# A change to a kernel

A Trainium2 kernel in Tile for eight cores. Each change is traced through the code before it is run; then its result is given, and at the end why.

## The inputs

From the reference program:

~~~python
kernel_name = 'mk_recurrent_d1_jaxref_r4_32292f'
~~~

The reference program's inputs, by name, type and shape, before any split over the cores:

~~~text
L0_attn_x: bfloat16 [1, 4096, 256]
L0_attn_ln_gamma: bfloat16 [256]
L0_attn_ln_beta: bfloat16 [256]
L0_attn_W_up: bfloat16 [256, 256]
L0_attn_b_up: bfloat16 [256]
L0_attn_conv_w: bfloat16 [128, 1, 3]
L0_attn_conv_b: bfloat16 [128]
L0_attn_W_delta: bfloat16 [128, 128]
L0_attn_b_delta: bfloat16 [128]
L0_attn_W_B: bfloat16 [128, 64]
L0_attn_W_C: bfloat16 [128, 64]
L0_attn_A_log: bfloat16 [128, 64]
L0_attn_D: bfloat16 [128]
L0_attn_W_down: bfloat16 [128, 256]
L0_attn_b_down: bfloat16 [256]
L0_ffn_gate: bfloat16 [256, 8]
L0_ffn_experts_w1: bfloat16 [8, 256, 1024]
L0_ffn_experts_w2: bfloat16 [8, 1024, 256]
L0_ffn_experts_w3: bfloat16 [8, 256, 1024]
~~~

## The kernel

This version passes the check below.

~~~python
import numpy as np
import ml_dtypes
from contextlib import ExitStack
from concourse import mybir, bass
F = mybir.dt.float32
B = mybir.dt.bfloat16
U32 = mybir.dt.uint32
A = mybir.ActivationFunctionType
O = mybir.AluOpType
ET = mybir.EngineType
G = [list(range(8))]
CAP = 160
NE = 8
BF = ml_dtypes.bfloat16
EPS = 1e-5
def input_shard_spec():
    return {"L0_attn_A_log": (("core_a", "core_b", "hbm"), None)}
def _consts():
    ident = np.eye(128)
    tri = (np.arange(128)[:, None] < np.arange(128)[None, :]).astype(np.float64)
    ones = np.ones((128, 128))
    sely = np.zeros((128, 8, 16))
    selb = np.zeros((64, 8, 128))
    for j in range(8):
        for dd in range(2):
            sely[dd * 64:(dd + 1) * 64, j, 2 * j + dd] = 1
            for q in range(4):
                selb[q * 16 + 2 * j + dd, j, dd * 64:(dd + 1) * 64] = 1
    iota = np.broadcast_to(np.arange(CAP), (128, CAP))
    c = np.concatenate([ident, tri, ones, sely.reshape(128, -1), iota], axis=1)
    return c.astype(BF), selb.reshape(64, -1).astype(BF)
def kernel(tc, ins, outs):
    nc = tc.nc
    x = ins["L0_attn_x"]
    cb_np, selb_np = _consts()
    cb_d = nc.inline_tensor(cb_np, name="cbf")
    selb_d = nc.inline_tensor(selb_np, name="selbd")
    slot = np.stack([np.arange(128), 128 + np.arange(128) % 32], axis=1)
    fconst = np.concatenate(
        [np.eye(128), np.broadcast_to(np.arange(8), (128, 8)), slot], axis=1
    ).astype(np.float32)
    cf_d = nc.inline_tensor(fconst, name="cf32")
    mask_np = np.ones((8, 128), np.float32)
    mask_np[0] = 0
    mask_d = nc.inline_tensor(mask_np, name="hmask")
    with ExitStack() as st:
        cp = st.enter_context(tc.sbuf_pool(name="cp", bufs=1))
        wp = st.enter_context(tc.sbuf_pool(name="wp", bufs=3))
        xp = st.enter_context(tc.sbuf_pool(name="xp", bufs=1))
        fst = ExitStack()
        st1 = ExitStack()
        tp = fst.enter_context(tc.sbuf_pool(name="tp", bufs=1))
        ps = st.enter_context(tc.psum_pool(name="ps", bufs=1))
        dp = st.enter_context(tc.tile_pool(name="dr", bufs=1, space=bass.MemoryType.DRAM))
        st.enter_context(tc.manual_schedule(engines={ET.Activation, ET.SP, ET.Pool, ET.DVE, ET.PE}))
        nc.scalar.preload_act_table_set("natural_log_exp_and_others")
        def bank2(name):
            return ps.tile([128, 2, 512], F, name=name, tag="Gp", bufs=3)
        pid = nc.sync.partition_id()
        xt = cp.tile([128, 6, 256], B, name="xt")
        nc.vector.memset(xt[:, 1, :], 0.0)
        nc.vector.memset(xt[:, 5, :], 0.0)
        xr = x[0].rearrange("(p r q) h -> r q p h", p=4, r=8, q=128)
        xq = x[0].rearrange("(t q) h -> t q h", q=128)
        xh = x[0, 7 * 128:31 * 128].rearrange("(p r q) h -> r p q h", p=3, r=8, q=128)
        nc.sync.dma_start(out=xt[:, 0, :], in_=xr[bass.ds(pid, 1), :, 0, :].rearrange("o q h -> (o q) h"))
        nc.sync.dma_start(out=xt[0:2, 1, :], in_=xq[bass.ds((pid + 31) % 32, 1), 126:128, :].rearrange("o q h -> (o q) h"))
        nc.sync.dma_start(out=xt[:, 2:5, :], in_=xr[bass.ds(pid, 1), :, 1:4, :].rearrange("o q p h -> (o q) p h"))
        for p in range(3):
            nc.sync.dma_start(out=xt[2 * p:2 * p + 2, 5, :], in_=xh[bass.ds(pid, 1), p, 126:128, :].rearrange("o q h -> (o q) h"))
        hm = cp.tile([128, 1], F, name="hm")
        nc.sync.dma_start(out=hm[:], in_=mask_d[bass.ds(pid, 1), :].rearrange("o q -> q o"))
        wup = tp.tile([128, 2, 256], B, name="wup")
        nc.scalar.dma_start(out=wup[:], in_=ins["L0_attn_W_up"].rearrange("(k p) d -> p k d", p=128))
        gam = cp.tile([128, 2], B, name="gam")
        bet = cp.tile([128, 2], B, name="bet")
        bup = cp.tile([128, 2], B, name="bup")
        nc.scalar.dma_start(out=gam[:], in_=ins["L0_attn_ln_gamma"].rearrange("(k p) -> p k", p=128))
        cf = cp.tile([128, 138], F, name="cf")
        nc.scalar.dma_start(out=cf[:], in_=cf_d[:, :])
        identf = cf[:, 0:128]
        iota8 = cf[:, 128:136]
        slotid = cf[:, 136:138]
        vec = cp.tile([128, 6], B, name="vec")
        nc.gpsimd.dma_start(out=bup[:], in_=ins["L0_attn_b_up"].rearrange("(k p) -> p k", p=128))
        nc.gpsimd.dma_start(out=bet[:], in_=ins["L0_attn_ln_beta"].rearrange("(k p) -> p k", p=128))
        nc.gpsimd.dma_start(out=vec[:, 0:3], in_=ins["L0_attn_conv_w"].rearrange("d o k -> d (o k)"))
        for i, nm in enumerate(("L0_attn_conv_b", "L0_attn_b_delta", "L0_attn_D")):
            nc.gpsimd.dma_start(out=vec[:, 3 + i:4 + i], in_=ins[nm].rearrange("(p o) -> p o", o=1))
        wdl = cp.tile([128, 128], B, name="wdl")
        nc.gpsimd.dma_start(out=wdl[:], in_=ins["L0_attn_W_delta"][:, :])
        wb2 = cp.tile([128, 2, 64], B, name="wb2")
        wc2 = cp.tile([128, 2, 64], B, name="wc2")
        nc.gpsimd.dma_start(out=wb2[:, 0, :], in_=ins["L0_attn_W_B"][:, :])
        nc.gpsimd.dma_start(out=wc2[:, 0, :], in_=ins["L0_attn_W_C"][:, :])
        selbt = cp.tile([64, 8, 128], B, name="selbt")
        nc.sync.dma_start(out=selbt[:], in_=selb_d[:, :].rearrange("p (j c) -> p j c", j=8))
        cb = cp.tile([128, 3 * 128 + 128 + CAP], B, name="cb")
        nc.sync.dma_start(out=cb[:], in_=cb_d[:, :])
        ident = cb[:, 0:128]
        tri = cb[:, 128:256]
        ones = cb[:, 256:384]
        sely = cb[:, 384:512].rearrange("p (j c) -> p j c", j=8)
        iota = cb[:, 512:512 + CAP]
        gtb = cp.tile([128, 2, 8], B, name="gtb")
        nc.sync.dma_start(out=gtb[:], in_=ins["L0_ffn_gate"].rearrange("(k p) e -> p k e", p=128))
        alog = tp.tile([8, 128], B, name="alog")
        nc.sync.dma_start(out=alog[:], in_=ins["L0_attn_A_log"].rearrange("(j dd) n -> j (dd n)", dd=2))
        w1t, w3t, w2t = {}, {}, {}
        def load_13(e):
            w1t[e] = wp.tile([128, 2, 1024], B, name="w1", tag="w1")
            w3t[e] = wp.tile([128, 2, 1024], B, name="w3", tag="w3")
            nc.sync.dma_start(out=w1t[e][:], in_=ins["L0_ffn_experts_w1"][e].rearrange("(k p) i -> p k i", p=128))
            nc.sync.dma_start(out=w3t[e][:], in_=ins["L0_ffn_experts_w3"][e].rearrange("(k p) i -> p k i", p=128))
        def load_2(e):
            w2t[e] = wp.tile([128, 8, 256], B, name="w2", tag="w2")
            nc.sync.dma_start(out=w2t[e][:], in_=ins["L0_ffn_experts_w2"][e].rearrange("(c p) h -> p c h", p=128))
        def load_w(e):
            if e < NE:
                load_13(e)
                load_2(e)
        eps = cp.tile([128, 2], F, name="eps")
        nc.vector.memset(eps[:, 0:1], EPS)
        nc.vector.memset(eps[:, 1:2], EPS * EPS)
        for h in (wb2, wc2):
            nc.gpsimd.tensor_copy(out=h[:, 1, :], in_=h[:, 0, :])
        st6 = cp.tile([128, 6, 6], F, name="st6")
        mv = cp.tile([128, 6, 2], F, name="mv")
        lnw = cp.tile([128, 6], F, name="lnw")
        rs12 = cp.tile([128, 6], F, name="rs12")
        yn = tp.tile([128, 6, 256], F, name="yn")
        def ln(s0, s1):
            for t in range(s0, s1):
                nc.vector.bn_stats(out=st6[:, t, :], in_=xt[:, t, :])
            for t in range(s0, s1):
                nc.vector.bn_aggr(out=mv[:, t, :], in_=st6[:, t, :])
        def ln_act(s0, s1):
            sl = slice(s0, s1)
            nc.scalar.activation(out=lnw[:, sl], in_=mv[:, sl, 1], func=A.Ln, bias=eps[:, 1:2], scale=1.0 + EPS)
            nc.scalar.activation(out=rs12[:, sl], in_=lnw[:, sl], func=A.Exp, scale=-0.5)
        nb12 = cp.tile([128, 6], F, name="nb12")
        nb1 = cp.tile([128, 6], F, name="nb1")
        def ln_pool(s0, s1):
            sl = slice(s0, s1)
            nc.vector.scalar_tensor_tensor(out=nb12[:, sl], in0=mv[:, sl, 0], scalar=-1.0, in1=rs12[:, sl], op0=O.mult, op1=O.mult)
            for t in range(s0, s1):
                nc.gpsimd.tensor_scalar(out=yn[:, t, :], in0=xt[:, t, :], scalar1=rs12[:, t:t + 1], scalar2=nb12[:, t:t + 1], op0=O.mult, op1=O.add)
        def ln_norm(s0, s1, eng):
            for t in range(s0, s1):
                eng.tensor_scalar(out=yn[:, t, :], in0=xt[:, t, :], scalar1=mv[:, t, 0:1], scalar2=rs12[:, t:t + 1], op0=O.subtract, op1=O.mult)
        ln(0, 1)
        ln_act(0, 1)
        ln(1, 2)
        ln_act(1, 2)
        gamf = cp.tile([128, 2], F, name="gamf")
        nc.vector.tensor_copy(out=gamf[:], in_=gam[:])
        wupg = cp.tile([128, 2, 256], B, name="wupg")
        ln_norm(0, 1, nc.vector)
        ln_norm(1, 2, nc.vector)
        for k in range(2):
            nc.vector.tensor_scalar(out=wupg[:, k, :], in0=wup[:, k, :], scalar1=gamf[:, k:k + 1], scalar2=None, op0=O.mult)
        pm = ps.tile([128, 2], F, name="pm", tag="M")
        for c in range(2):
            for k in range(2):
                nc.tensor.matmul(pm[:, c:c + 1], lhsT=wup[:, k, c * 128:(c + 1) * 128], rhs=bet[:, k:k + 1], start=k == 0, stop=k == 1)
        bias_up = cp.tile([128, 2], F, name="bias_up")
        vf = cp.tile([128, 6], F, name="vf")
        kc = cp.tile([128, 3], F, name="kc")
        def prep():
            nc.vector.tensor_tensor(out=bias_up[:], in0=pm[:], in1=bup[:], op=O.add)
            nc.vector.tensor_copy(out=vf[:], in_=vec[:])
            nc.vector.tensor_reduce(out=kc[:, 0:1], in_=vf[:, 0:3], op=O.add, axis=mybir.AxisListType.X)
            nc.vector.scalar_tensor_tensor(out=kc[:, 2:3], in0=hm[:], scalar=-1.0, in1=bias_up[:, 0:1], op0=O.add, op1=O.mult)
            nc.vector.scalar_tensor_tensor(out=kc[:, 1:2], in0=kc[:, 0:1], scalar=bias_up[:, 0:1], in1=vf[:, 3:4], op0=O.mult, op1=O.add)
        yn32 = tp.tile([128, 2, 4, 128], F, name="yn32")
        ub = cp.tile([128, 4, 128], B, name="ub")
        yb, dlt, dud, dlt_c, dud_c = {}, [], [], {}, {}
        B2 = [cp.tile([128, 8, 128], B, name=f"B2_{p}") for p in range(4)]
        C2 = [cp.tile([128, 8, 128], B, name=f"C2_{p}") for p in range(4)]
        fr = {}
        ylo = tp.tile([128, 2, 4, 128], B, name="ylo")
        def front_up(g, p0, n, slots, hs):
            y2 = [bank2("yT")[:, 0, :], ps.tile([128, 512], F, name="yT1", tag="Y")]
            yT = [y2[k][:, 0:130 * n].rearrange("p (a b) -> p a b", a=n) for k in range(2)]
            for k in range(2):
                for i, s in enumerate(slots):
                    nc.tensor.transpose(yT[k][:, i, 2:130], yn[:, s, k * 128:(k + 1) * 128], identf)
                nc.tensor.transpose(yT[k][:, :, 0:2], yn[0:2 * n, hs, k * 128:(k + 1) * 128], identf[0:2 * n, 0:2 * n])
            ynb = cp.tile([128, 2, n, 130], B, name=f"ynb{g}")
            yb[g] = ynb
            nc.vector.tensor_copy(out=ynb[:, 0], in_=yT[0])
            nc.scalar.activation(out=ynb[:, 1], in_=yT[1], func=A.Copy)
            fr[g, 5] = yT
        def front_y32(g, p0, n, ks=(0, 1)):
            yT = fr[g, 5]
            for k in ks:
                nc.scalar.activation(out=yn32[:, k, p0:p0 + n], in_=yT[k][:, :, 2:130], func=A.Copy)
        def front_lo(g, p0, n):
            nc.gpsimd.tensor_tensor(out=ylo[:, :, p0:p0 + n], in0=yn32[:, :, p0:p0 + n], in1=yb[g][:, :, :, 2:130], op=O.subtract)
        def front_conv(g, p0, n):
            ynb = yb[g]
            lp = bank2("lp")[:, 0, 0:130 * n].rearrange("p (a b) -> p a b", a=n)
            for k in range(2):
                nc.tensor.matmul(lp, lhsT=wupg[:, k, 0:128], rhs=ynb[:, k], start=k == 0, stop=k == 1)
            fr[g, 3] = lp
        def front_conv2(g, p0, n):
            lp = fr[g, 3]
            c1 = tp.tile([128, n, 128], F, name=f"c1{g}")
            fr[g, 4] = c1
            if g == 1:
                nc.scalar.activation(out=c1[:], in_=lp[:, :, 2:130], func=A.Identity, scale=vf[:, 2:3], bias=kc[:, 1:2])
        def front_conv3(g, p0, n):
            lp = fr[g, 3]
            c1 = fr[g, 4]
            if g == 0:
                nc.vector.tensor_scalar(out=c1[:], in0=lp[:, :, 2:130], scalar1=vf[:, 2:3], scalar2=kc[:, 1:2], op0=O.mult, op1=O.add)
                nc.vector.tensor_scalar(out=lp[:, 0, 0:2], in0=lp[:, 0, 0:2], scalar1=hm[:], scalar2=kc[:, 2:3], op0=O.mult, op1=O.add)
            front_conv3a(g)
            front_conv3b(g, p0, n)
        def front_conv3a(g):
            lp, c1 = fr[g, 3], fr[g, 4]
            nc.vector.scalar_tensor_tensor(out=c1[:], in0=lp[:, :, 1:129], scalar=vf[:, 1:2], in1=c1[:], op0=O.mult, op1=O.add)
        def front_conv3b(g, p0, n):
            lp, c1 = fr[g, 3], fr[g, 4]
            nc.vector.scalar_tensor_tensor(out=c1[:], in0=lp[:, :, 0:128], scalar=vf[:, 0:1], in1=c1[:], op0=O.mult, op1=O.add)
            eu = tp.tile([128, n, 128], F, name=f"eu{g}")
            nc.vector.tensor_scalar(out=eu[:], in0=c1[:], scalar1=-80.0, scalar2=None, op0=O.max)
            fr[g, 0] = (c1, eu)
        def front_eu(g, p0, n):
            c1, eu = fr[g, 0]
            nc.scalar.activation(out=eu[:], in_=eu[:], func=A.Exp, scale=-1.0)
            nc.scalar.activation(out=eu[:], in_=eu[:], func=A.Ln, bias=1.0)
            nc.scalar.activation(out=eu[:], in_=eu[:], func=A.Exp, scale=-1.0)
        def front_u(g, p0, n):
            c1, eu = fr[g, 0]
            u = ub[:, p0:p0 + n, :]
            nc.vector.tensor_tensor(out=u, in0=c1[:], in1=eu[:], op=O.mult)
        def front_delta(g, p0, n):
            u = ub[:, p0:p0 + n, :]
            z2 = bank2("zb")
            z3 = bank2("zc")
            zd, bps = (z2[:, k, 0:128 * n].rearrange("p (a b) -> p a b", a=n) for k in range(2))
            cps = z3[:, 0, 0:128 * n].rearrange("p (a b) -> p a b", a=n)
            nc.tensor.matmul(zd, lhsT=wdl[:], rhs=u, start=True, stop=True)
            nc.tensor.matmul(bps, lhsT=wb2[:].rearrange("p a b -> p (a b)"), rhs=u, start=True, stop=True)
            nc.tensor.matmul(cps, lhsT=wc2[:].rearrange("p a b -> p (a b)"), rhs=u, start=True, stop=True)
            fr[g, 2] = (zd, bps, cps)
        def front_delta2(g, p0, n):
            front_delta2a(g, p0, n)
            front_delta2b(g, p0, n)
        def front_delta2a(g, p0, n):
            u = ub[:, p0:p0 + n, :]
            zd, bps, cps = fr[g, 2]
            az = tp.tile([128, n, 128], F, name=f"az{g}")
            nc.scalar.activation(out=az[:], in_=zd, func=A.Abs, bias=vf[:, 4:5])
            nc.scalar.activation(out=az[:], in_=az[:], func=A.Exp, scale=-1.0)
            nc.scalar.activation(out=az[:], in_=az[:], func=A.Ln, bias=1.0)
            dlf = tp.tile([128, n, 128], F, name=f"dlf{g}")
            b2l = tp.tile([128, n, 128], B, name=f"b2l{g}")
            if g == 1:
                nc.scalar.activation(out=dlf[:], in_=zd, func=A.Relu, bias=vf[:, 4:5])
                nc.scalar.activation(out=b2l[:], in_=bps, func=A.Copy)
            else:
                nc.vector.tensor_scalar(out=dlf[:], in0=zd, scalar1=vf[:, 4:5], scalar2=0.0, op0=O.add, op1=O.max)
                nc.vector.tensor_copy(out=b2l[:], in_=bps)
            c2l = tp.tile([128, n, 128], B, name=f"c2l{g}")
            nc.scalar.activation(out=c2l[:], in_=cps, func=A.Copy)
            fr[g, 6] = (u, az, dlf, b2l, c2l)
        def front_delta2b(g, p0, n):
            u, az, dlf, b2l, c2l = fr[g, 6]
            nc.vector.tensor_tensor(out=dlf[:], in0=dlf[:], in1=az[:], op=O.add)
            dul = tp.tile([128, n, 128], B, name=f"dul{g}")
            nc.vector.tensor_tensor(out=dul[:], in0=dlf[:], in1=u, op=O.mult)
            hl = tp.tile([128, 2, n, 128], B, name=f"hl{g}")
            nc.vector.tensor_copy(out=hl[:, 0], in_=dlf[:])
            nc.vector.tensor_tensor(out=hl[:, 1], in0=dlf[:], in1=hl[:, 0], op=O.subtract)
            fr[g, 1] = (b2l, c2l, dul, hl)
        exd = {}
        dus = tp.tile([16, 1, 8, 128], B, name="dus")
        for g, (p0, n) in enumerate(((0, 1), (1, 3))):
            exd[g] = (cp.tile([64, n, 8, 128], B, name=f"dlt{g}"), dp.tile([16, n, 8, 128], B, name=f"dud{g}"))
            for i in range(n):
                dlt_c[p0 + i] = (exd[g][0], i)
                dud_c[p0 + i] = (exd[g][1], i)
        def ex_outs(g, p0, n):
            return ([dus[:]] if g == 0 else []) + [exd[g][0][:], exd[g][1][:]] + [B2[p][:] for p in range(p0, p0 + n)] + [C2[p][:] for p in range(p0, p0 + n)]
        def ex_send(cc, g, p0, n):
            dl_t, du_t = exd[g]
            b2l, c2l, dul, hl = fr[g, 1]
            pat = "R (S a) q c -> S a q R c"
            S = cc.sems
            i1 = 0
            ib, ic = [], []
            def bB(i):
                ib.append(cc.remote_dma_broadcast_einops(B2[p0 + i][:], b2l[:, i], remote_sem=S[2 + 2 * i], repeat="R p c -> S p R c"))
            def bC(i):
                ic.append(cc.remote_dma_broadcast_einops(C2[p0 + i][:], c2l[:, i], remote_sem=S[3 + 2 * i], repeat="R p c -> S p R c"))
            if g == 0:
                bB(0)
            for q in range(4):
                i1 += cc.remote_dma_broadcast_einops(dl_t[16 * q:16 * q + 16], hl[:, q % 2], remote_sem=S[1], rearrange=pat)
            if g == 0:
                i2 = cc.remote_dma_broadcast_einops(dus[:], dul[:], remote_sem=S[4], rearrange=pat)
            i0 = cc.remote_dma_broadcast_einops(du_t[:], dul[:], remote_sem=S[0], rearrange=pat)
            if g == 0:
                bC(0)
            else:
                for i in range(n):
                    bB(i)
                    bC(i)
            cc.wait_inc(S[0], i0, acquire=[du_t[:]])
            cc.wait_inc(S[1], i1, acquire=[dl_t[:]])
            if g == 0:
                cc.wait_inc(S[4], i2, acquire=[dus[:]])
            for i in range(n):
                cc.wait_inc(S[2 + 2 * i], ib[i], acquire=[B2[p0 + i][:]])
                cc.wait_inc(S[3 + 2 * i], ic[i], acquire=[C2[p0 + i][:]])
        lnv = cp.tile([128, 6], F, name="lnv")
        rstd1 = cp.tile([128, 6], F, name="rstd1")
        std2 = cp.tile([128, 6], F, name="std2")
        xnb = cp.tile([128, 4, 256], B, name="xnb")
        with tc.collective(replica_groups=G, shared_outs=ex_outs(0, 0, 1), sems=5) as cc:
            front_up(0, 0, 1, [0], 1)
            prep()
            ln(2, 3)
            front_conv(0, 0, 1)
            front_conv2(0, 0, 1)
            front_y32(0, 0, 1)
            front_conv3(0, 0, 1)
            front_eu(0, 0, 1)
            ln(3, 6)
            ln_act(2, 6)
            front_u(0, 0, 1)
            ln_pool(2, 6)
            front_delta(0, 0, 1)
            front_delta2(0, 0, 1)
            nc.scalar.activation(out=lnv[:], in_=mv[:, :, 1], func=A.Ln, bias=eps[:, 0:1])
            nc.scalar.activation(out=rstd1[:], in_=lnv[:], func=A.Exp, scale=-0.5)
            nc.scalar.activation(out=std2[:], in_=lnw[:], func=A.Exp, scale=0.5)
            nc.vector.scalar_tensor_tensor(out=nb1[:], in0=mv[:, :, 0], scalar=-1.0, in1=rstd1[:], op0=O.mult, op1=O.mult)
            nc.vector.tensor_tensor(out=std2[:], in0=std2[:], in1=rstd1[:], op=O.mult)
            ex_send(cc, 0, 0, 1)
        pa = ps.tile([128, 8], B, name="pa", tag="M")
        nc.tensor.transpose(pa[:, 0:8], alog[:], ident[0:8, 0:8])
        aneg = cp.tile([128, 8], F, name="aneg")
        nc.scalar.activation(out=aneg[:], in_=pa[:], func=A.Exp)
        nc.vector.tensor_scalar(out=aneg[:], in0=aneg[:], scalar1=-1.0, scalar2=None, op0=O.mult)
        last = cp.tile([128, 8], F, name="last")
        dub, dAs, ypsd, bs = {}, {}, {}, {}
        def load_du(p, q):
            du_t, i = dud_c[p]
            t = xp.tile([128, 2, 1024], B, name="dub", tag="dub", bufs=4)
            dub[p, q] = t
            for dd in range(2):
                src = du_t[:].rearrange("(j dd) q r c -> dd q j (r c)", dd=2)[dd:dd + 1, i, 2 * q:2 * q + 2, :]
                nc.sync.dma_start(out=t[64 * dd:64 * dd + 64], in_=src.broadcast_to((64, 2, 1024)))
        def ex(s):
            p, j = divmod(s, 8)
            dl_t, i = dlt_c[p]
            dA = xp.tile([128, 1024], F, name="dA", tag="dA", bufs=7)
            dAs[s] = dA
            dl = bank2("dl")
            for hh in range(2):
                nc.tensor.matmul(dl[:, hh, :], lhsT=selbt[32 * hh:32 * hh + 32, j, :], rhs=dl_t[32 * hh:32 * hh + 32, i, 4 * hh:4 * hh + 4, :],
                                 start=True, stop=True, tile_position=(32 * hh, 0))
            nc.scalar.activation(out=dA[:], in_=dl[:].rearrange("p a b -> p (a b)"), func=A.Exp, scale=aneg[:, j:j + 1])
        def bstep(s):
            p, j = divmod(s, 8)
            b = xp.tile([128, 1024], B, name="b", tag="b", bufs=4)
            bs[s] = b
            if s < 1:
                t = bank2("dup")
                for hh in range(2):
                    nc.tensor.matmul(t[:, hh, :], lhsT=selbt[0:16, j, :], rhs=dus[:, 0, 4 * hh:4 * hh + 4, :], start=True, stop=True)
                for hh in range(2):
                    nc.vector.tensor_tensor(out=b[:, 512 * hh:512 * hh + 512], in0=B2[p][:, 4 * hh:4 * hh + 4].rearrange("p a b -> p (a b)"), in1=t[:, hh, :], op=O.mult)
                return
            nc.gpsimd.tensor_tensor(out=b[:], in0=B2[p][:].rearrange("p a b -> p (a b)"), in1=dub[p, j // 2][:, j % 2, :], op=O.mult)
        hs, chs = {}, {}
        PCH = (1, 2, 4, 5, 6, 8, 10, 11, 12, 14, 16, 17, 18, 20, 22, 25, 28, 29, 30)
        def hstep(s):
            p, j = divmod(s, 8)
            h = xp.tile([128, 1024], B, name="h", tag="h", bufs=3)
            hs[s] = h
            nc.vector.tensor_tensor_scan(out=h[:], data0=dAs[s][:], data1=bs[s][:], initial=0.0 if p == 0 else last[:, j:j + 1], op0=O.mult, op1=O.add)
        def chstep(s):
            p, j = divmod(s, 8)
            h = hs[s]
            if p < 3:
                nc.scalar.activation(out=last[:, j:j + 1], in_=h[:, 1023:1024], func=A.Copy)
            ch = xp.tile([128, 1024], B, name="ch", tag="ch", bufs=3)
            chs[s] = ch
            eng = nc.gpsimd if s in PCH else nc.vector
            eng.tensor_tensor(out=ch[:], in0=C2[p][:].rearrange("p a b -> p (a b)"), in1=h[:], op=O.mult)
        def ystep(s):
            p, j = divmod(s, 8)
            if j == 0:
                t = [ps.tile([128, 512], F, name="yps", tag="M" if p % 2 else "Y", bufs=1)]
                ypsd[p] = t * 2 if p < 3 else t + [ps.tile([128, 512], F, name="yps", tag="Y", bufs=1)]
            for hh in range(2):
                nc.tensor.matmul(ypsd[p][hh][32 * hh:32 * hh + 16, :], lhsT=sely[:, j, :], rhs=chs[s][:, hh * 512:(hh + 1) * 512],
                                 start=j == 0, stop=j == 7, tile_position=(0, 32 * hh))
        nex, nb, nl = [0], [0], [0]
        ysb, yT_in = {}, {}
        def yevac(p):
            y = xp.tile([16, 8, 128], B, name="ysb", tag="ysb", bufs=1)
            for hh in range(2):
                if p == 3 and hh == 1:
                    nc.vector.tensor_copy(out=y[:, 4:8, :], in_=ypsd[p][1][32:48, :].rearrange("p (a b) -> p a b", a=4))
                    continue
                nc.scalar.activation(out=y[:, 4 * hh:4 * hh + 4, :], in_=ypsd[p][hh][32 * hh:32 * hh + 16, :].rearrange("p (a b) -> p a b", a=4), func=A.Copy)
            ysb[p] = y
        def LD(k=1):
            for _ in range(k):
                if nl[0] < 16:
                    load_du(nl[0] // 4, nl[0] % 4)
                    nl[0] += 1
        def E(k=1):
            for _ in range(k):
                if nex[0] < 32:
                    ex(nex[0])
                    nex[0] += 1
        def bpre(k):
            while nb[0] < min(32, k):
                bstep(nb[0])
                nb[0] += 1
        pend = []
        def slot(s, nE=0, units=(), pe=(), mid=(), b=3):
            if s % 2 == 1 and s > 2:
                LD()
            bpre(s + b)
            if s < 32:
                hstep(s)
            while pend:
                unit_hid(*pend.pop(0))
            for u in units:
                unit_mm(*u)
                pend.append(u)
            E(nE)
            if 11 <= s < 27 and s % 8 == 3:
                yevac(s // 8 - 1)
            if 0 <= s - 3 < 32:
                ystep(s - 3)
            for f in pe:
                f()
            if 0 <= s - 1 < 32:
                chstep(s - 1)
            if 11 <= s < 27 and s % 8 == 3:
                send_y(s // 8 - 1)
            for f in mid:
                f()
        def send_y(p):
            yr = cp.tile([128, 128], B, name=f"yr{p}")
            with tc.collective(replica_groups=G, shared_outs=[yr[:]], sems=1) as cc:
                i = cc.remote_dma_broadcast_einops(yr[:], ysb[p][:], remote_sem=cc.sems[0], rearrange="R a S c -> S (R a) c")
                cc.wait_inc(cc.sems[0], i, acquire=[yr[:]])
            yT_in[p] = yr
        load_w(0)
        LD(4)
        load_w(1)
        load_w(2)
        TS = [0, 2, 3, 4]
        cc1 = st1.enter_context(tc.collective(replica_groups=G, shared_outs=ex_outs(1, 1, 3), sems=8))
        front_up(1, 1, 3, [2, 3, 4], 5)
        front_y32(1, 1, 3, (0,))
        front_conv(1, 1, 3)
        front_conv2(1, 1, 3)
        front_conv3a(1)
        bpre(1)
        E(1)
        front_y32(1, 1, 3, (1,))
        E(1)
        for p in range(4):
            t = TS[p]
            nc.gpsimd.tensor_scalar(out=xnb[:, p, :], in0=xt[:, t, :], scalar1=rstd1[:, t:t + 1], scalar2=nb1[:, t:t + 1], op0=O.mult, op1=O.add)
        front_lo(0, 0, 1)
        bpre(2)
        front_lo(1, 1, 3)
        slot(0, 0, b=2)
        front_conv3b(1, 1, 3)
        front_eu(1, 1, 3)
        E(1)
        slot(1, 0, b=2)
        front_u(1, 1, 3)
        lg = ps.tile([128, 4, 8], F, name="lg", tag="M")
        for p in range(4):
            for k in range(2):
                hi = yb[0][:, k, 0, 2:130] if p == 0 else yb[1][:, k, p - 1, 2:130]
                nc.tensor.matmul(lg[:, p, :], lhsT=hi, rhs=gtb[:, k, :], start=k == 0, stop=False)
                nc.tensor.matmul(lg[:, p, :], lhsT=ylo[:, k, p, :], rhs=gtb[:, k, :], start=False, stop=k == 1)
        front_delta(1, 1, 3)
        L = lg
        m8 = cp.tile([128, 4, 8], F, name="m8")
        ix = cp.tile([128, 4, 8], U32, name="ix")
        for p in range(4):
            nc.vector.max(out=m8[:, p, :], in_=L[:, p, :])
            nc.vector.max_index(out=ix[:, p, :], in_max=m8[:, p, :], in_values=L[:, p, :])
        ixf = cp.tile([128, 4, 2], F, name="ixf")
        nc.vector.tensor_copy(out=ixf[:], in_=ix[:, :, 0:2])
        oh = [cp.tile([128, 4, 8], F, name=f"oh{i}") for i in range(2)]
        i8b = iota8.unsqueeze(1).broadcast_to((128, 4, 8))
        for i in range(2):
            nc.vector.tensor_tensor(out=oh[i][:], in0=i8b, in1=ixf[:, :, i:i + 1].broadcast_to((128, 4, 8)), op=O.is_equal)
        sel = cp.tile([128, 4, 8], B, name="sel")
        nc.vector.tensor_tensor(out=sel[:], in0=oh[0][:], in1=oh[1][:], op=O.add)
        dm = cp.tile([128, 4], F, name="dm")
        nc.vector.tensor_tensor(out=dm[:], in0=m8[:, :, 1], in1=m8[:, :, 0], op=O.subtract)
        nc.vector.tensor_tensor(out=dm[:, 0:1], in0=dm[:, 0:1], in1=std2[:, 0:1], op=O.mult)
        nc.vector.tensor_tensor(out=dm[:, 1:4], in0=dm[:, 1:4], in1=std2[:, 2:5], op=O.mult)
        w12 = cp.tile([128, 2, 4], F, name="w12")
        e2 = cp.tile([128, 4], F, name="e2")
        nc.scalar.activation(out=e2[:], in_=dm[:], func=A.Exp)
        pp = ps.tile([128, 5, 8], F, name="pp", tag="M")
        for p in range(4):
            for p2 in range(p + 1):
                nc.tensor.matmul(pp[:, p, :], lhsT=tri if p2 == p else ones, rhs=sel[:, p2, :], start=p2 == 0, stop=p2 == p)
        for p in range(4):
            nc.tensor.matmul(pp[:, 4, :], lhsT=ones, rhs=sel[:, p, :], start=p == 0, stop=p == 3)
        front_delta2a(1, 1, 3)
        slot(2, 0, b=3)
        E(1)
        front_delta2b(1, 1, 3)
        bpre(7)
        ex_send(cc1, 1, 1, 3)
        st1.close()
        nc.vector.tensor_scalar(out=w12[:, 0, :], in0=e2[:], scalar1=1.0, scalar2=None, op0=O.add)
        nc.vector.reciprocal(out=w12[:, 0, :], in_=w12[:, 0, :])
        nc.vector.tensor_tensor(out=w12[:, 1, :], in0=e2[:], in1=w12[:, 0, :], op=O.mult)
        for i in range(2):
            nc.vector.tensor_tensor(out=oh[i][:], in0=oh[i][:], in1=w12[:, i, :].unsqueeze(2).broadcast_to((128, 4, 8)), op=O.mult)
        tokw = cp.tile([128, 4, 8], F, name="tokw")
        nc.vector.tensor_tensor(out=tokw[:], in0=oh[0][:], in1=oh[1][:], op=O.add)
        pos = cp.tile([128, 4, 8], F, name="pos")
        nc.vector.scalar_tensor_tensor(out=pos[:], in0=pp[:, 0:4], scalar=1.0, in1=sel[:], op0=O.add, op1=O.mult)
        nc.vector.tensor_scalar(out=pos[:], in0=pos[:], scalar1=-1.0, scalar2=None, op0=O.add)
        cnt = cp.tile([1, 9], mybir.dt.int32, name="cnt")
        nc.vector.tensor_copy(out=cnt[:, 0:8], in_=pp[0:1, 4, :])
        nc.vector.tensor_reduce(out=cnt[:, 8:9], in_=pp[0:1, 4, :], op=O.max, axis=mybir.AxisListType.X)
        slot(3, 2)
        tokwb = cp.tile([128, 4, 8], B, name="tokwb")
        nc.vector.tensor_copy(out=tokwb[:], in_=tokw[:])
        posd = dp.tile([32, 128], B, name="posd")
        ptp = ps.tile([32, 128], F, name="ptp", tag="M")
        nc.tensor.transpose(ptp[:], pos[:].rearrange("p a b -> p (a b)"), identf)
        ptb = cp.tile([32, 128], B, name="ptb")
        nc.vector.tensor_copy(out=ptb[:], in_=ptp[:])
        sr = cp.tile([128, 4, 128], B, name="sr")
        us = cp.tile([128, 4, 128], B, name="us")
        def right():
            rp = bank2("rp")[:, 0, :].rearrange("p (a b) -> p a b", a=4)
            for g, (a, b) in enumerate(((0, 1), (1, 4))):
                for k in range(2):
                    nc.tensor.matmul(rp[:, a:b, :], lhsT=wupg[:, k, 128:256], rhs=yb[g][:, k, :, 2:130], start=k == 0, stop=k == 1)
            nc.scalar.activation(out=sr[:], in_=rp, func=A.Silu, bias=bias_up[:, 1:2])
        def mkus():
            nc.vector.scalar_tensor_tensor(out=us[:], in0=ub[:], scalar=vf[:, 5:6], in1=sr[:], op0=O.mult, op1=O.mult)
        fst.close()
        sp = st.enter_context(tc.sbuf_pool(name="sp", bufs=1, reuse_waits="tile"))
        PT = sp.tile([128, NE, 2, 4, 128], B, name="PT")
        eo = sp.tile([128, NE, 2, 256], B, name="eo")
        wsf = cp.tile([128, NE, 2], F, name="wsf")
        xg, hid = {}, {}
        UN = [(0, 1, 2), (3, 4, 5), (6, 7)]
        Pd = {}
        def mkP(e):
            P = sp.tile([128, 4, CAP], B, name="P", tag="P", bufs=2)
            for p in range(4):
                nc.vector.tensor_scalar(out=P[:, p, :], in0=iota, scalar1=pos[:, p, e:e + 1], scalar2=None, op0=O.is_equal)
            Pd[e] = P
        def gather(e):
            P = Pd[e]
            xgw = bank2("xgp")[:, 0, :]
            xgp = xgw[:, 0:2 * CAP].rearrange("p (a b) -> p a b", a=2)
            wsp = xgw[:, 2 * CAP:2 * CAP + 2]
            for hk in range(2):
                for p in range(4):
                    nc.tensor.matmul(xgp[:, hk, :], lhsT=xnb[:, p, hk * 128:(hk + 1) * 128], rhs=P[:, p, :], start=p == 0, stop=p == 3)
            xg[e] = sp.tile([128, 2, CAP], B, name="xg", tag="xg", bufs=2)
            for p in range(4):
                nc.tensor.matmul(wsp[:, 0:1], lhsT=P[:, p, 0:128], rhs=tokwb[:, p, e:e + 1], start=p == 0, stop=p == 3)
            for p in range(4):
                for c in range(4):
                    nc.tensor.matmul(wsp[32 * c:32 * c + 32, 1:2], lhsT=P[:, p, 128:160], rhs=tokwb[:, p, e:e + 1], start=p == 0, stop=p == 3, tile_position=(0, 32 * c))
            nc.scalar.activation(out=xg[e][:], in_=xgp, func=A.Copy)
            nc.scalar.activation(out=wsf[:, e, :], in_=wsp, func=A.Copy)
            hid[e] = sp.tile([128, 8, CAP], B, name="hid", tag="hid", bufs=2)
        upd = {}
        ACTU = {(e, i) for e in range(NE) for i in range(3)}
        def unit_mm(e, i):
            ics = UN[i]
            n = len(ics)
            gu = bank2("gu")
            gp, up = (gu[:, k, 0:3 * CAP].rearrange("p (a b) -> p a b", a=3) for k in range(2))
            for dst, w in ((gp, w1t[e]), (up, w3t[e])):
                for a, ic in enumerate(ics):
                    for k in range(2):
                        nc.tensor.matmul(dst[:, a, :], lhsT=w[:, k, ic * 128:(ic + 1) * 128], rhs=xg[e][:, k, :], start=k == 0, stop=k == 1)
            sg = sp.tile([128, 3, CAP], B, name="sg", tag="sg", bufs=5)
            nc.scalar.activation(out=sg[:, 0:n], in_=gp[:, 0:n], func=A.Silu)
            if (e, i) in ACTU:
                uc = sp.tile([128, 3, CAP], B, name="uc", tag="uc", bufs=5)
                nc.scalar.activation(out=uc[:, 0:n], in_=up[:, 0:n], func=A.Copy)
                up = uc
            upd[e, i] = (sg, up)
        def unit_hid(e, i):
            ics = UN[i]
            n = len(ics)
            sg, up = upd.pop((e, i))
            nc.vector.tensor_tensor(out=hid[e][:, ics[0]:ics[0] + n, :], in0=sg[:, 0:n], in1=up[:, 0:n], op=O.mult)
        def down(e):
            ep = bank2("ep")
            for ic in range(8):
                nc.tensor.matmul(ep[:, 0, 0:256], lhsT=hid[e][:, ic, 0:128], rhs=w2t[e][:, ic, :], start=ic == 0, stop=ic == 7)
            for h in range(2):
                for c in range(4):
                    nc.tensor.matmul(ep[32 * c:32 * c + 32, 1, 0:256], lhsT=hid[e][:, 4 * h + c, 128:160], rhs=w2t[e][:, 4 * h + c, :], start=h == 0, stop=h == 1, tile_position=(0, 32 * c))
            for b in range(2):
                nc.scalar.activation(out=eo[:, e, b, :], in_=ep[:, b, 0:256], func=A.Copy, scale=wsf[:, e, b:b + 1])
        def mkPT(e):
            for b in range(2):
                nc.vector.tensor_scalar(out=PT[:, e, b], in0=posB[:, :, e, :], scalar1=slotid[:, b:b + 1], scalar2=None, op0=O.is_equal)
        gb = sp.tile([128, 4, 256], B, name="gb")
        def mkzero():
            nc.gpsimd.memset(ffx[:], 0.0)
        fpt = []
        def combine(*es):
            def run():
                if not fpt:
                    fpt.append(bank2("fp"))
                    for a in range(2):
                        nc.tensor.matmul(fpt[0][:, a, :], lhsT=ident, rhs=ffx[:, 2 * a:2 * a + 2, :].rearrange("p a b -> p (a b)"), start=True, stop=False)
                fp = fpt[0][:].rearrange("p a (b c) -> p (a b) c", b=2)
                for e in es:
                    for p in range(4):
                        for b in range(2):
                            nc.tensor.matmul(fp[:, p, :], lhsT=PT[:, e, b, p, :], rhs=eo[:, e, b, :], start=False, stop=False)
            return run
        def combine_end():
            fp = fpt[0][:].rearrange("p a (b c) -> p (a b) c", b=2)
            for a in range(2):
                nc.tensor.matmul(fpt[0][:, a, :], lhsT=ident, rhs=ffx[:, 2 * a:2 * a + 2, :].rearrange("p a b -> p (a b)"), start=False, stop=True)
            nc.scalar.activation(out=gb[:], in_=fp, func=A.Silu)
        ov = []
        def overflow(e, c):
            posk = sp.tile([128, 4], F, name="posk")
            nc.vector.tensor_scalar(out=posk[:], in0=pos[:, :, e], scalar1=-float(CAP + 128 * c), scalar2=None, op0=O.add)
            P = sp.tile([128, 4, CAP], B, name="P", tag="P", bufs=2)
            for p in range(4):
                nc.vector.tensor_scalar(out=P[:, p, 0:128], in0=iota[:, 0:128], scalar1=posk[:, p:p + 1], scalar2=None, op0=O.is_equal)
            w1 = wp.tile([128, 2, 1024], B, name="w1", tag="w1")
            w3 = wp.tile([128, 2, 1024], B, name="w3", tag="w3")
            w2 = wp.tile([128, 8, 256], B, name="w2", tag="w2")
            nc.sync.dma_start(out=w1[:], in_=ins["L0_ffn_experts_w1"][e].rearrange("(k p) i -> p k i", p=128))
            nc.sync.dma_start(out=w3[:], in_=ins["L0_ffn_experts_w3"][e].rearrange("(k p) i -> p k i", p=128))
            nc.sync.dma_start(out=w2[:], in_=ins["L0_ffn_experts_w2"][e].rearrange("(c p) h -> p c h", p=128))
            t = ov[0]
            for hk in range(2):
                for p in range(4):
                    nc.tensor.matmul(t[:, 0, 128 * hk:128 * hk + 128], lhsT=xnb[:, p, hk * 128:(hk + 1) * 128], rhs=P[:, p, 0:128], start=p == 0, stop=p == 3)
            for p in range(4):
                nc.tensor.matmul(t[:, 0, 256:257], lhsT=P[:, p, 0:128], rhs=tokwb[:, p, e:e + 1], start=p == 0, stop=p == 3)
            for p in range(4):
                nc.tensor.matmul(t[:, 1, 128 * p:128 * p + 128], lhsT=P[:, p, 0:128], rhs=ident, start=True, stop=True)
            xo = sp.tile([128, 2, CAP], B, name="xg", tag="xg", bufs=2)
            wso = sp.tile([128, 1], F, name="wso")
            nc.scalar.activation(out=xo[:, :, 0:128], in_=t[:, 0, 0:256].rearrange("p (a b) -> p a b", a=2), func=A.Copy)
            nc.scalar.activation(out=wso[:], in_=t[:, 0, 256:257], func=A.Copy)
            po = sp.tile([128, 4, CAP], B, name="P", tag="P", bufs=2)
            nc.scalar.activation(out=po[:, :, 0:128], in_=t[:, 1, :].rearrange("p (a b) -> p a b", a=4), func=A.Copy)
            ho = sp.tile([128, 8, CAP], B, name="hid", tag="hid", bufs=2)
            for ics in UN:
                n = len(ics)
                gu = ov[1]
                for k2, w in enumerate((w1, w3)):
                    for a, ic in enumerate(ics):
                        for k in range(2):
                            nc.tensor.matmul(gu[:, k2, 128 * a:128 * a + 128], lhsT=w[:, k, ic * 128:(ic + 1) * 128], rhs=xo[:, k, 0:128], start=k == 0, stop=k == 1)
                sg = sp.tile([128, 3, CAP], B, name="sg", tag="sg", bufs=5)
                g3 = gu[:, :, 0:128 * n].rearrange("p k (a b) -> p k a b", a=n)
                nc.scalar.activation(out=sg[:, 0:n, 0:128], in_=g3[:, 0], func=A.Silu)
                nc.vector.tensor_tensor(out=ho[:, ics[0]:ics[0] + n, 0:128], in0=sg[:, 0:n, 0:128], in1=g3[:, 1], op=O.mult)
            ep = ov[0]
            for ic in range(8):
                nc.tensor.matmul(ep[:, 0, 0:256], lhsT=ho[:, ic, 0:128], rhs=w2[:, ic, :], start=ic == 0, stop=ic == 7)
            eoo = sp.tile([128, 256], B, name="eoo")
            nc.scalar.activation(out=eoo[:], in_=ep[:, 0, 0:256], func=A.Copy, scale=wso[:])
            cm = ov[1][:].rearrange("p a (b c) -> p (a b) c", b=2)
            for p in range(4):
                nc.tensor.matmul(cm[:, p, :], lhsT=po[:, p, 0:128], rhs=eoo[:], start=True, stop=True)
            nc.vector.tensor_tensor(out=ffx[:], in0=ffx[:], in1=cm, op=O.add)
        def overflows():
            ov.extend([bank2("ov0"), bank2("ov1")])
            with tc.If(nmax > CAP):
                for e in range(NE):
                    ne = nc.values_load(cnt[0:1, e:e + 1], min_val=0, max_val=512)
                    for c in range(3):
                        with tc.If(ne > CAP + 128 * c):
                            overflow(e, c)
        fin = {}
        def final_a(ps_):
            n = len(ps_)
            op = bank2("op")[:].rearrange("p a (b c) -> p (a b) c", b=2)
            fin[ps_] = op
            gts = []
            for p in ps_:
                gt = sp.tile([128, 128], B, name=f"gt{p}")
                nc.vector.tensor_tensor(out=gt[:], in0=yT_in[p][:], in1=sr[:, p], op=O.mult)
                gts.append(gt)
            for i, p in enumerate(ps_):
                nc.tensor.matmul(op[:, i, :], lhsT=us[:, p], rhs=wdn[:], start=True, stop=False)
                nc.tensor.matmul(op[:, i, :], lhsT=ident, rhs=xnb[:, p, :], start=False, stop=False)
                nc.tensor.matmul(op[:, i, :], lhsT=ones[0:1, :], rhs=bdn[:], start=False, stop=False)
                nc.tensor.matmul(op[:, i, :], lhsT=gts[i][:], rhs=wdn[:], start=False, stop=True)
        def final_b(ps_, parts, cc, sems):
            n = len(ps_)
            of = sp.tile([128, n, 256], F, name=f"of{ps_[0]}")
            ob = sp.tile([128, n, 256], B, name=f"ob{ps_[0]}")
            nc.vector.tensor_tensor(out=of[:], in0=fin[ps_][:, 0:n], in1=gb[:, ps_[0]:ps_[0] + n, :], op=O.mult)
            for i, p in enumerate(ps_):
                nc.vector.tensor_tensor(out=ob[:, i], in0=of[:, i], in1=xt[:, TS[p], :], op=O.add)
            incs = []
            for (i, p, a, b), sem in zip(parts, sems):
                incs.append(cc.remote_dma_broadcast_einops(evs[p][a:b], ob[a:b, i], remote_sem=sem, repeat="R p c -> S p R c"))
            for (i, p, a, b), sem, inc in zip(parts, sems, incs):
                cc.wait_inc(sem, inc, acquire=[evs[p][a:b]])
        def store(p, a=0, b=128):
            nc.sync.dma_start(out=outs[0][0].rearrange("(p r q) h -> p q r h", p=4, r=8)[p, a:b], in_=evs[p][a:b])
        wdn = cp.tile([128, 256], B, name="wdn")
        nc.sync.dma_start(out=wdn[:], in_=ins["L0_attn_W_down"][:, :])
        bdn = cp.tile([1, 256], B, name="bdn")
        nc.sync.dma_start(out=bdn[:], in_=ins["L0_attn_b_down"].rearrange("(o h) -> o h", o=1))
        def W(s0, e0, first=(), mid=()):
            slot(s0, 0, ((e0, 0), (e0, 1), (e0, 2)), pe=first, mid=mid)
            if e0 + 3 < NE:
                load_13(e0 + 3)
            slot(s0 + 1, 0, ((e0 + 1, 0), (e0 + 1, 1), (e0 + 1, 2)))
            if e0 + 4 < NE:
                load_13(e0 + 4)
        def dn(e):
            def run():
                down(e)
                if e + 3 < NE:
                    load_2(e + 3)
            return run
        def ga(e):
            return lambda: gather(e)
        def mp(*es):
            return lambda: [mkP(e) for e in es if e < NE]
        def pt(*es):
            return lambda: [mkPT(e) for e in es]
        ffx = sp.tile([128, 4, 256], B, name="ffx")
        posB = sp.tile([128, 4, 8, 128], B, name="posB")
        def ldpos():
            nc.scalar.dma_start(out=posd[:], in_=ptb[:])
            nc.sync.dma_start(out=posB[:], in_=posd[:].rearrange("(o p e) c -> o p e c", o=1, p=4).broadcast_to((128, 4, 8, 128)))
        nmax = nc.values_load(cnt[0:1, 8:9], min_val=0, max_val=512)
        mkP(0)
        mkP(1)
        slot(4, 3, pe=(ga(0), ga(1)))
        W(5, 0, (right,))
        slot(7, 2, pe=(dn(0), ldpos), mid=(mp(2), mkus))
        slot(8, 1, pe=(dn(1), ga(2)), mid=(mp(3),))
        slot(9, 2, pe=(ga(3),))
        W(10, 2)
        slot(12, 2, pe=(dn(2),), mid=(mp(4),))
        slot(13, 1, pe=(dn(3), ga(4)), mid=(mp(5), pt(0)))
        slot(14, 2, pe=(ga(5),), mid=(pt(1),))
        W(15, 4)
        slot(17, 2, pe=(dn(4),), mid=(mp(6),))
        slot(18, 1, pe=(dn(5), ga(6)), mid=(mp(7), pt(2)))
        slot(19, 2, pe=(ga(7),), mid=(pt(3),))
        W(20, 6, (), (mkzero,))
        slot(22, 2, pe=(dn(6), combine(0, 1)), mid=(pt(4), pt(5)))
        slot(23, 2, pe=(dn(7), combine(2, 3),), mid=(pt(6),))
        slot(24, 2, pe=(combine(4, 5),), mid=(pt(7),))
        overflows()
        slot(25, 2, pe=(combine(6, 7),))
        evs = [wp.tile([128, 8, 256], B, name="w2", tag="w2") for _ in range(3)] + [wp.tile([128, 8, 256], B, name="w1", tag="w1")]
        yl = [cp.tile([128, 128], B, name=f"yr{p}") for p in (2, 3)]
        def a2a(p, cc, sem):
            i = cc.remote_dma_broadcast_einops(yl[p - 2][:], ysb[p][:], remote_sem=sem, rearrange="R a S c -> S (R a) c")
            cc.wait_inc(sem, i, acquire=[yl[p - 2][:]])
            yT_in[p] = yl[p - 2]
        with tc.collective(replica_groups=G, shared_outs=[t[:] for t in yl + evs], sems=7) as cc:
            S = cc.sems
            slot(26, 2, pe=(combine_end,))
            slot(27, 2, pe=(lambda: yevac(2), lambda: a2a(2, cc, S[0])), mid=(lambda: final_a((0, 1)),))
            slot(28, mid=(lambda: final_b((0, 1), ((0, 0, 0, 128), (1, 1, 0, 128)), cc, S[1:3]),))
            store(0)
            store(1)
            slot(29, mid=(lambda: final_a((2,)),))
            slot(30, mid=(lambda: final_b((2,), ((0, 2, 0, 128),), cc, S[3:4]),))
            store(2)
            for t in range(31, 35):
                slot(t)
            yevac(3)
            a2a(3, cc, S[4])
            final_a((3,))
            final_b((3,), ((0, 3, 0, 64), (0, 3, 64, 128)), cc, S[5:7])
            store(3, 0, 64)
            store(3, 64, 128)
~~~

## The check

Each version is built for the chip and then run in the instruction-level simulator with its race detector on. The run must end, and the outputs must be finite and agree with the reference within bounds. A version can fail by a data race, a semaphore race, a deadlock, NaN or inf, wrong values, a read of memory that it has not written, or a refusal by the build. The simulator fills memory that was never written with NaN and refuses most reads of bytes that still belong to an earlier tile. Tile gives a tile its slot at its first write; tiles of one tag take their slots in the order in which the code first writes them, while other ready work may be reordered; a deadlock over slots is found when the kernel is built.

## Change 1, to the kernel above

~~~diff
--- before.py
+++ after.py
@@ -771,9 +771,9 @@
         slot(19, 2, pe=(ga(7),), mid=(pt(3),))
         W(20, 6, (), (mkzero,))
         slot(22, 2, pe=(dn(6), combine(0, 1)), mid=(pt(4), pt(5)))
+        overflows()
         slot(23, 2, pe=(dn(7), combine(2, 3),), mid=(pt(6),))
         slot(24, 2, pe=(combine(4, 5),), mid=(pt(7),))
-        overflows()
         slot(25, 2, pe=(combine(6, 7),))
         evs = [wp.tile([128, 8, 256], B, name="w2", tag="w2") for _ in range(3)] + [wp.tile([128, 8, 256], B, name="w1", tag="w1")]
         yl = [cp.tile([128, 128], B, name=f"yr{p}") for p in (2, 3)]
@@ -784,11 +784,11 @@
         with tc.collective(replica_groups=G, shared_outs=[t[:] for t in yl + evs], sems=7) as cc:
             S = cc.sems
             slot(26, 2, pe=(combine_end,))
-            slot(27, 2, pe=(lambda: yevac(2), lambda: a2a(2, cc, S[0])), mid=(lambda: final_a((0, 1)),))
-            slot(28, mid=(lambda: final_b((0, 1), ((0, 0, 0, 128), (1, 1, 0, 128)), cc, S[1:3]),))
+            slot(27, 2, pe=(lambda: yevac(2), lambda: a2a(2, cc, S[0])))
+            slot(28, mid=(lambda: final_a((0, 1)),))
+            slot(29, mid=(lambda: final_b((0, 1), ((0, 0, 0, 128), (1, 1, 0, 128)), cc, S[1:3]), lambda: final_a((2,))))
             store(0)
             store(1)
-            slot(29, mid=(lambda: final_a((2,)),))
             slot(30, mid=(lambda: final_b((2,), ((0, 2, 0, 128),), cc, S[3:4]),))
             store(2)
             for t in range(31, 35):
~~~

### Trace

1. The diff, hunk by hunk.
 - `overflows()` moves from after slot 24 to after slot 22. It touches PSUM tag Gp (`ov0`, `ov1`), SBUF tags P, xg, hid, sg, w1, w3 and w2, the tiles `posk`, `wso` and `eoo`, and the accumulator tile `ffx`.
 - `final_a((0, 1))` moves from slot 27 to slot 28: Gp `op`, `gt0`, `gt1`.
 - `final_b((0, 1), …)` moves from slot 28 to slot 29 with `S[1:3]`. `final_a((2,))` stays in slot 29, now behind it and ahead of `store(0)` and `store(1)`.

2. Which tiles become live across the conditional block? `dn(7)` runs in slot 23, so `hid[7]`, read by `lhsT=hid[e][:, ic, 0:128]`, and `w2t[7]` must survive it. `dn(6)` is in slot 22, so `hid[6]` and `w2t[6]` are finished. `W(20, 6)` puts units (7,0..2) in slot 21. Slot 22 drains them in `while pend`, so `hid[7]` is fully written and every sg and uc is consumed before the block.

3. Does tag hid (bufs=2) run out? `overflow` is traced 24 times (8 experts × 3), each with one `ho`. Strict rotation would give the second `ho` the slot of `hid[7]`, whose last reader comes later: a cycle. Slots, however, come from a free pool. The passing Gp code shows this too: `fp` is taken in slot 22 and read until slot 26, while slot 23 adds two `dl` and one `ep` and slot 24 two more `dl`, five tiles through two free slots. So each `ho` reuses the slot `hid[6]` left, after the previous `ho`'s last matmul. One free slot is enough, since an instance holds one `ho`.

4. Tag w2 (bufs=3): 5 and 6 are released and 7 is held. An instance needs one, so two are free. `load_2(e + 3)` starts nothing beyond 7. For w1 and w3 the last readers are the unit matmuls of slot 21. P holds two per instance (P, po), both free after `ga(7)` in slot 19. xg needs one; `xg[7]` was last read in slot 21. sg needs up to three of five. None of these depends on later work.

5. PSUM during the block: Gp has three two-bank slots. Slot 22 takes `dl`, `dl`, `ep`, then `fp`; the Exp and the scaled Copy evacuate the first three on ScalarE without waiting on anything after the block. Then `fp`, `ov0` and `ov1` fill Gp exactly. Tag Y holds the open `yps` for p=2 in its own bank, and matmuls in other banks do not clear its bits.

6. Is `ffx` still counted once? `mkzero` runs in W(20). `combine(0, 1)` opens `fp` with `start=True` from zeroed `ffx`, before the block. The block adds in place: `in0=ffx[:], in1=cm`. `combine_end` adds `ffx` once in slot 26. The add's write follows the opening read as a tracked dependency, so the sum is unchanged whether or not the branch is taken.

7. Other state at the block: E calls reach 26 by the end of slot 22, so dA 23, 24 and 25 are live of seven. b 23 and 24 are live of four. `LD` in slot 23 loads index 14, needed at step 28 and brought in by `bpre` at slot 25. The block reads `pos`, `tokwb`, `xnb` and `cnt`, all written by slot 4.

8. The tail. Slot 27 keeps `yevac(2)` and `a2a(2, …)`, which sets `yT_in[2]`. Slot 28's `final_a` reads `yT_in[0]` and `yT_in[1]`, set by `send_y` in slots 11 and 19. Slot 29 runs `final_b` before `final_a((2,))`; `fin[(0, 1)]` was filled in slot 28, and `gb` in slot 26.

9. Could the waits form a cycle between cores? `final_b` issues both sends, then `wait_inc` on S[1] and S[2]. The sends read local `ob` data, finished earlier in the same program on each core. `final_a((2,))` behind the waits is not needed by those sends. S[3] to S[6] keep their order, and each semaphore still has one send and one wait.

10. Are the stores late or early? `store(0)` and `store(1)` follow the whole of slot 29, after the acquiring waits on `evs[0]` and `evs[1]`. The `evs` tiles need all three w2 slots and one w1 slot; `dn(7)` and the block both precede them. For Gp, `op(0,1)` and `op(2)` use two slots once `fp` is read by the Silu; ex has ended at 32.

11. Weighing: no fault stands. The riskiest new access is the block's `ho` write beside live `hid[7]`; it closes on `down(6)` having freed the other slot, `bufs=2`, and pool allocation. The residual risk is how the builder hands out slots inside the conditional. The forecast is a pass.

Verdict before the run: it passes the check (chance of passing: 85 in 100).

### Result

The version deadlocked.

~~~text
concourse.bass_interp.DeadlockException: Deadlock detected!
Tile w2_1837 (needed by I-1812, BassTileConditionalBlock from kernel.py::693) is waiting for a slot of tag 'w2' (without tag= or offset=, a tile's tag is its name) of pool 'wp' (bufs=3); only 1 of that tag's slots is held (by w2_1478), but this control-flow block can't start until as many are free as its body uses.
If the tiles on a line above must be live at the same time, raise bufs= for their tag or give some of them another tag.
Core 0, ins I-4158, InstDMACopy from kernel.py::356 deadlocked waiting for instruction I-1812, BassTileConditionalBlock from kernel.py::693 to start in instruction I-4158
Core 0, ins I-4159, InstDMACopy from kernel.py::356 deadlocked waiting for instruction I-4158, InstDMACopy from kernel.py::356 to start in instruction I-4159
Core 0, ins I-4161, InstTensorTensor from kernel.py::378 deadlocked waiting for instruction I-1812, BassTileConditionalBlock from kernel.py::693 to start in instruction I-4161
Core 0, ins I-4163, InstTensorScalarPtr from kernel.py::385 deadlocked waiting for instruction I-1812, BassTileConditionalBlock from kernel.py::693 to start in instruction I-4163
Core 0, ins I-4166, InstMatmult from kernel.py::364 deadlocked waiting for instruction I-1812, BassTileConditionalBlock from kernel.py::693 to start in instruction I-4166
Core 0, ins I-4166, InstMatmult from kernel.py::364 deadlocked waiting for instruction I-1864, InstMatmult from kernel.py::677 to start in instruction I-4166
Core 0, ins I-4167, InstMatmult from kernel.py::364 deadlocked waiting for instruction I-1864, InstMatmult from kernel.py::677 to start in instruction I-4167
Core 0, ins I-4167, InstMatmult from kernel.py::364 deadlocked waiting for instruction I-4166, InstMatmult from kernel.py::364 to start in instruction I-4167
Core 0, ins I-4168, InstActivation from kernel.py::366 deadlocked waiting for instruction I-4167, InstMatmult from kernel.py::364 to complete in instruction I-4168
[cut]
~~~

## Trying a fix

The first line says that the conditional block I-1812 needs slots of tag `w2` (`bufs=3`), that `w2_1478` alone holds one, and that the block waits for as many as its body uses. With two free it still waits, so the body counts for all three. The holder is `w2t[7]`: `down(5)` and `down(6)` have released the others, while `dn(7)` is still in slot 23. I-4158 and I-4161 wait for I-1812, so slot 23's work cannot start and the slot never returns. Moving `overflows()` before slot 23 set this off. `hid[7]` has the same reader and is likely the same trap. A repair must put `down(7)` before the block; slot 22 has already drained its units, so `dn(7)` fits there and the early block stays.

~~~diff
--- before.py
+++ after.py
@@ -771,7 +771,7 @@
         slot(19, 2, pe=(ga(7),), mid=(pt(3),))
         W(20, 6, (), (mkzero,))
-        slot(22, 2, pe=(dn(6), combine(0, 1)), mid=(pt(4), pt(5)))
+        slot(22, 2, pe=(dn(6), dn(7), combine(0, 1)), mid=(pt(4), pt(5)))
         overflows()
-        slot(23, 2, pe=(dn(7), combine(2, 3),), mid=(pt(6),))
+        slot(23, 2, pe=(combine(2, 3),), mid=(pt(6),))
         slot(24, 2, pe=(combine(4, 5),), mid=(pt(7),))
         slot(25, 2, pe=(combine(6, 7),))
~~~

Before the block every `w2` and `hid` slot now has its last reader, as do w1, w3, xg, P and sg. Slot 22 takes five Gp tiles, two `dl`, two `ep` and `fp`; the second `ep` reuses a slot that an earlier Exp on ScalarE releases, so three slots suffice, and `fp` leaves two for `ov0` and `ov1`. The remaining risk is a fault in the moved tail that the deadlock hid; its order reads sound. Chance of passing: 89 in 100.

The patched version passed the check.

The run confirms that the last reads of `w2t[7]` and `hid[7]` ahead of the block end the deadlock; the patched version was not run on a chip. The `hid` part was guessed and stays untested alone, since `dn(7)` releases both. The patch cures the fault for the check. It gives up only `down(7)` behind the block; `overflows()` and the moved tail stay. The "must" in the text before the run is too strong: separate tags for the block's `w2` and `hid` tiles are another place, if room is made for them in SBUF.

## Why change 1 failed

The rule comes from the message: a control-flow block starts only once as many slots of a tag are free as its body uses. Two free slots did not meet that demand, so it is not the one slot of a single arm; it follows that the `w2` tiles of the 8 × 3 = 24 traced arms are counted together. Before the change, slot 23 with `dn(7)` stood ahead of `overflows()`, so all earlier `w2` and `hid` tiles had been read.

On a chip. The build stops while the instructions are being ordered, so no program exists and nothing reaches a chip.

The trace in hindsight. Step 3 asked the right question about `hid[7]` and closed it wrongly with "One free slot is enough, since an instance holds one `ho`." Step 4 repeated this for the blamed tag: "An instance needs one, so two are free." Slot reuse was inferred from Gp tiles in straight-line code and carried into `tc.If`, which Tile schedules as one discrete unit. The printed code showed the outer `tc.If(nmax > CAP)` around all the arms and a tile of the shared tag still to be read behind it. That the demand must be free all at once is known from the message.

Step 7 miscounts: `bpre(s + b)` at slot 25 stops at step 27, so step 28 comes at slot 26. That error did not cause the failure. In step 9 `final_a((2,))` stands "behind the waits" in the order of the code only: `cc.wait_inc` by default executes nothing, and `final_a((2,))` accesses none of the buffers that these waits acquire. Step 11's closing reason falls with step 3.

To carry over. When a `tc.If` block that allocates from shared tags is added or moved earlier, or a reader is moved behind it, list every tile of those tags whose last reader now follows the block, and require the body's whole slot demand to be free at the block's start, not one slot per arm.
